# A change to a kernel

A Trainium2 kernel in raw Bass. Each change is traced through the code before it is run; then its result is given, and at the end why.

## The inputs

From the reference program:

~~~python
kernel_name = 'mk_conv_preact_d4_conv_nchw2048_r2_3e54d6'
~~~

The reference program's inputs, by name, type and shape:

~~~text
x: float32 [4, 1024, 32, 32]
L0_conv_cfc_w: float32 [1024, 3]
L0_conv_bn_w: float32 [1024]
L0_conv_bn_b: float32 [1024]
L1_conv_cfc_w: float32 [1024, 3]
L1_conv_bn_w: float32 [1024]
L1_conv_bn_b: float32 [1024]
L2_conv_cfc_w: float32 [1024, 3]
L2_conv_bn_w: float32 [1024]
L2_conv_bn_b: float32 [1024]
L3_conv_conv_w: float32 [1024, 1024, 1, 9]
L3_conv_conv_b: float32 [1024]
L3_conv_prelu_a: float32 []
~~~

## The kernel

This version passes the check below. Parts that the changes do not touch are left out, as marked.

~~~python
import concourse.bass as bass
from concourse import mybir
from contextlib import ExitStack
import itertools
def gated_norm_and_column_scan_kernel(nc, x_cols, w_t, gate_params, conv_bias, prelu_slope, out_cols):
    fp32 = mybir.dt.float32
    fp32r = mybir.dt.float32r
    bf16 = mybir.dt.bfloat16
    fp16 = mybir.dt.float16
    i32 = mybir.dt.int32
    ALU = mybir.AluOpType
    ACT = mybir.ActivationFunctionType
    AX = mybir.AxisListType
    P, CT, COLS, NH = x_cols.shape
    N = 4
    H = NH // N
    C = CT * P
    PIX = H * COLS
    LAYERS = gate_params.shape[1]
    GROUP = C // 32
    NSTAT = 3
    MEDIAN_RANK = C * NSTAT // 2 - 1
    GN_EPS = 1e-5
# ... lines 24 to 26 left out
    BN_DIV = 1.0 / (1.0 + 1e-5) ** 0.5
    HALF = C // 2
    STEPS = 2 * (COLS - 1)
# ... lines 30 to 35 left out
    TERMS = MARKED + 2
    VALUES = NSTAT * CT
    EACH = VALUES // SHARES // 2 * P
# ... lines 39 to 45 stand in the diff
            return ctx.enter_context(nc.sbuf_tensor(name, shape, dt))
        def pb(name, shape, dt=fp32):
            return ctx.enter_context(nc.psum_tensor(name, shape, dt))
        def sem(name):
            return ctx.enter_context(nc.semaphore(name))
        x_sb = sb("x_sb", [P, CT, COLS, NH])
# ... lines 52 to 61 left out
        a_scale = sb("a_scale", [P, N, CT])
        a_shift = sb("a_shift", [P, N, CT])
        g_scale = sb("g_scale", [P, N, CT])
        g_shift = sb("g_shift", [P, N, CT])
        bias = sb("bias", [P, CT])
        neg_bias = sb("neg_bias", [P, CT])
        slope = sb("slope", [P, 1])
        neg_slope = sb("neg_slope", [P, 1])
        scratch = ExitStack()
        def tmp(name, shape, dt=fp32):
            return scratch.enter_context(nc.sbuf_tensor(name, shape, dt))
        pilot = tmp("pilot", [P, N, CT])
        half_max = tmp("half_max", [P, 2, N, CT])
        last_max = tmp("last_max", [P, N])
# ... lines 76 to 78 left out
        cent = tmp("cent", [P, 1 + NSTAT, N, CT])
        grown = tmp("grown", [P, 2, N, CT])
        unit = tmp("unit", [P, N, NSTAT, CT])
        tall = tmp("tall", [P, N, NSTAT, CT])
        cube = tmp("cube", [P, N, NSTAT + 1, CT])
        below_flags = tmp("below_flags", [P, EACH], mybir.dt.uint8)
        params = tmp("params", [P, LAYERS, NSTAT + 2, CT])
# ... lines 86 to 105 left out
        rstd = tmp("rstd", [P, 2, N, CT])
        var = tmp("var", [P, 2, N, CT])
        t1 = tmp("t1", [P, 2, N, CT])
# ... lines 109 to 114 stand in the diff
        scaled = tmp("scaled", [P, N, CT])
        pulled = tmp("pulled", [P, N, CT])
        scratch.close()
# ... lines 118 to 135 left out
        ps_var = ps_second[:, 0:N * CT]
        ps_mid = ps_second[:, 64:64 + P]
        ps_med = ps_second[:, 256:256 + N]
        ps_lows = ps_second[:, 384:384 + N]
        ps_warm = ps_below[:, 0:512]
# ... lines 141 to 146 stand in the diff
        pairs_added = sem("pairs_added")
        pairs_read = sem("pairs_read")
        means_summed = sem("means_summed")
        pilot_ready = sem("pilot_ready")
# ... lines 151 to 156 stand in the diff
        w_hi_done = sem("w_hi_done")
        w_lo_done = sem("w_lo_done")
        dve_link = sem("dve_link")
# ... lines 160 to 164 left out
        unit_ready = sem("unit_ready")
# ... lines 166 to 212 left out
        def over_rows(v, cts=CT):
            return v[:, :, :].rearrange("p n c -> p c n").unsqueeze(3).broadcast_to([P, cts, N, H])
        def column(w, ct0=0, cts=CT):
            return x_sb[:, ct0:ct0 + cts, bass.ds(w, 1), :].rearrange("p c w m -> p c (w m)")
        def by_image(col):
# ... lines 218 to 223 stand in the diff
        ident_mean = pairs[:, 4 * C:4 * C + P]
        act_passes = 1 + N * CT
        def copies(k):
            pair = x_sb[:, k, COPY_COL:COPY_COL + 2, :].rearrange("p w m -> p (w m)")
            each = unit[:, :, k, :].rearrange("p n c -> p c n").unsqueeze(3).broadcast_to([P, CT, N, MARKS])
            return pair.rearrange("p (c n j) -> p c n j", n=N, j=MARKS), each
        def copied(t):
            return x_sb[:, t // 2, COPY_COL + t % 2, :]
        moves = stage[:, HALF:HALF + ROUNDS * TERMS].rearrange("p (k t) -> p k t", k=ROUNDS)
        moved = cells[:, 0:TERMS]
        last_moved = tall[:, :, :, :].rearrange("p n k c -> p (n k c)")[:, 0:2 * N * (MARKS + 1)]            .rearrange("p (u n j) -> p u n j", u=2, n=N)
        ps_halves = [ps_values[:, r * 512:r * 512 + EACH] for r in range(2)]
        act_signs = stage[:, 0:EACH // 2].bitcast(bf16)
        stage_col = stage[:, :].rearrange("p (c m) -> p c m", c=CT)
        @block.sync
# ... lines 239 to 248 stand in the diff
            sp.dma_start(stage_col, x_cols[:, :, COLS - 1, :]).then_inc(x_again, 16)
            with sp.Fori(0, COLS - 2) as b:
                w = COLS - 1 - b
                sp.compute_val(w)
                sp.wait_ge(out_ready, b + 1)
                sp.dma_start(stage_col, x_cols[:, :, bass.ds(w - 1, 1), :].rearrange("p c w m -> p c (w m)"))\
                    .then_inc(x_again, 16)
                sp.dma_start(out_cols[bass.ds(w, 1)].rearrange("w p (c m) -> p c (w m)", c=CT), column(w))\
                    .then_inc(out_stored, 16)
            sp.wait_ge(out_ready, COLS - 1)
            sp.dma_start(out_cols[1].rearrange("p (c m) -> p c m", c=CT), column(1)).then_inc(out_stored, 16)
            for q in range(4):
                pair = slice(2 * q, 2 * q + 2)
                sp.wait_ge(column_added, (STEPS - 1) * 4 + q + 5)
                sp.dma_start(out_cols[0].rearrange("p (c m) -> p c m", c=CT)[:, pair, :], column(0, 2 * q, 2))\
                    .then_inc(out_stored, 16)
            sp.wait_ge(out_stored, (COLS + 3) * 16)
        @block.gpsimd
        def _(pool):
# ... lines 268 to 327 left out
            for k in range(ROUNDS - 1):
                pool.tensor_scalar(moves[:, k, 0:MARKED].rearrange("p (n j) -> p n j", n=N),
                                   own[:, 0:N].unsqueeze(2).broadcast_to([P, N, MARKS]), STEP[k], 0.0,
# ... lines 331 to 360 stand in the diff
            pool.wait_ge(off_ready, 1)
            pool.tensor_tensor(off, off, cent[:, 1, :, :], ALU.add).then_inc(off_ready, 1)
            pool.wait_ge(off_ready, 2)
            pool.tensor_tensor(off_square, off, off, ALU.mult).then_inc(off_ready, 1)
            pool.wait_ge(consts_ready, CONSTS)
            w_thirds = iter(range(W_THIRDS))
            def split_low():
                for q in itertools.islice(w_thirds, 1):
# ... lines 369 to 374 stand in the diff
                pool.wait_ge(spread_high, layer + 1)
                split_low()
# ... lines 377 to 387 stand in the diff
            def plane_sum(plane, func, out, **affine):
                nonlocal passes
                if passes >= 2:
# ... lines 391 to 394 left out
            def plane_of(n, ct):
                return x_sb[:, ct, :, n * H:(n + 1) * H]
            for ct in range(CT):
                act.wait_ge(pilot_ready, ct + 1)
                act.activation(mean_div[:, :, ct], pilot[:, :, ct], ACT.Copy, scale=-PIX ** -0.5 / H).then_inc(act_shift_done, 1)
# ... lines 400 to 405 stand in the diff
            w_tiles = iter(range(CT))
            def split_high(count):
                for ct in itertools.islice(w_tiles, count):
                    act.wait_ge(w_loaded[ct], 16)
                    act.activation(w_hi[:, ct, :], w_raw[:, ct, :], ACT.Copy).then_inc(w_hi_done, 1)
            def count_signs(layer, k):
                with nc.allow_low_precision(reason="whole numbers up to 384 are exact in float16"):
                    act.activation(act_signs, ps_halves[0], ACT.Sign, bias=moves[:, k, MARKED:MARKED + 1], scale=-1.0,
# ... lines 414 to 417 left out
            for layer in range(LAYERS):
                act.wait_ge(unit_ready, 2 * layer + 1)
# ... lines 420 to 426 left out
                    act.wait_ge(act_counted, layer * ROUNDS + k)
                    count_signs(layer, k)
                act.wait_ge(logits_ready, layer + 1)
# ... lines 430 to 436 stand in the diff
                act.activation(act_buf[:, half], ps_prod[c if bank is None else bank][:, half], ACT.Copy)                    .then_inc(raw_copied, 1)
            def biased_sides(i, c, r):
                act.wait_ge(transposed, i * 4 + (2 * c + r + 1))
                for j in range(2):
                    ct = 4 * c + 2 * r + j
                    last = act.activation(act_buf[:, (2 * r + j) * P:(2 * r + j + 1) * P],
                                          ps_turn[r][:, j * P:(j + 1) * P], ACT.Identity,
                                          bias=bias[:, ct:ct + 1])
                last.then_inc(biased, 1)
                for j in range(2):
                    ct = 4 * c + 2 * r + j
                    last = act.activation(ps_below[:, r * 512 + j * P:r * 512 + (j + 1) * P],
                                          ps_turn[r][:, j * P:(j + 1) * P], ACT.Relu,
                                          bias=neg_bias[:, ct:ct + 1], scale=-1.0)
                last.then_inc(negated, 1)
# ... lines 452 to 469 left out
            for j in range(2):
                part = slice((2 + j) * P, (3 + j) * P)
                act.activation(act_buf[:, part], ps_prod[0][:, part], ACT.Copy).then_inc(raw_copied, 1)
            for j in range(2):
                act.wait_ge(transposed, final * 4 + 4 + j)
                act.activation(ps_below[:, 512 + j * P:512 + (j + 1) * P], ps_last_below[j], ACT.Relu,
                               bias=neg_bias[:, CT - 2 + j:CT - 1 + j], scale=-1.0).then_inc(negated, 1)
        @block.tensor
        def _(pe):
            def keep_warm(count, bank):
                for _ in range(count):
                    pe.matmul(bank[:, :], ones_bf[:, :], ones_bf[:, :].unsqueeze(1).broadcast_to([P, 4, P]), start=True, stop=True)
            pe.wait_ge(scale_ready, 1)
            for b in range(2):
                pe.wait_ge(x_loaded[0][b], 16)
                for w in range(b * COLS // 2, (b + 1) * COLS // 2):
                    last = pe.matmul(ps_sums[0], ident_mean, x_sb[:, 0, w, :], start=(w == 0), stop=(w == COLS - 1))
                last.then_inc(pairs_read, 1)
            added = 0
            for ct in range(1, CT):
                if ct >= 2:
                    pe.wait_ge(means_summed, ct - 1)
                for b in range(2):
                    parts = 2 if ct == CT - 1 and b == 1 else 1
                    for part in range(parts):
                        added += 1
                        pe.wait_ge(pairs_added, added)
                        for w in range(part * COLS // 8, COLS // 4 if part == parts - 1 else COLS // 8):
                            last = pe.matmul(ps_sums[ct % 2], ident_mean, pair_sums[:, ct % 2, b, w, :],
                                             start=(b == 0 and w == 0), stop=(b == 1 and w == COLS // 4 - 1))
                    last.then_inc(pairs_read, 1)
# ... lines 501 to 503 left out
            for layer in range(LAYERS + 1):
                pe.wait_ge(means_asked, layer + 1)
                if layer == 0:
                    pe.matmul(ps_means, group_ones[:, :], cent[:, 1, :, :].rearrange(flat), start=True, stop=True)\
                        .then_inc(means_given, 1)
                    keep_warm(2, ps_warm)
                    pe.wait_ge(vars_asked, 1)
                    pe.matmul(ps_var, group_ones[:, :], cent[:, 0, :, :].rearrange(flat), start=True, stop=True)\
                        .then_inc(vars_given, 1)
                else:
                    pe.matmul(ps_means, group_ones[:, :], gated_mean[:, :, :].rearrange(flat), start=False, stop=True)\
                        .then_inc(means_given, 1)
                    pe.wait_ge(vars_asked, layer + 1)
                    pe.matmul(ps_var, group_ones[:, :], grown[:, 0, :, :].rearrange(flat), start=True, stop=True)\
# ... lines 518 to 526 stand in the diff
                    elif t == 2:
                        pe.wait_ge(act_copied, layer + 1)
                    elif t == 4:
                        pe.wait_ge(pool_copied, layer + 1)
                    last = pe.transpose(ps_halves[t // NSTAT][:, t % NSTAT * P:(t % NSTAT + 1) * P], copied(t), ident[:, :])
                    if t == NSTAT - 1:
                        last.then_inc(spread_low, 1)
                last.then_inc(spread_high, 1)
                def over_lanes(counts, k):
                    return counts[:, k:k + 1].broadcast_to([P, P])
                for k in range(ROUNDS - 1):
                    keep_warm(4, ps_warm)
# ... lines 539 to 544 left out
                both = "p u n j -> p (u n j)"
                pe.matmul(ps_last, ones_bf[:, :], next_rank[:, :, :, :].rearrange(both), start=True, stop=False)
                firsts = ident[:, 0:MARKED].rearrange("p (n j) -> p n j", n=N)[:, :, 0]
                pe.wait_ge(thr_ready, layer * (ROUNDS - 1) + k)
                pe.matmul(ps_lows, moves[:, k, MARKED:MARKED + 1].broadcast_to([P, P]), firsts, start=True, stop=True)\
                    .then_inc(lows_given, 1)
                pe.wait_ge(act_counted, layer * ROUNDS + k + 1)
                pe.matmul(ps_last, over_lanes(balance, k), last_once[:, :, :, :].rearrange(both), start=False, stop=False)
                pe.wait_ge(dve_counted, layer * ROUNDS + k + 1)
                pe.matmul(ps_last, over_lanes(below, k), last_twice[:, :, :, :].rearrange(both), start=False, stop=True)\
                    .then_inc(floors_ready, 1)
                keep_warm(7, ps_warm)
                pe.wait_ge(tops_ready, layer + 1)
                pe.transpose(ps_mid[0:2 * N, 0:P], tops[:, :], ident[:, :]).then_inc(tops_turned, 1)
                keep_warm(1, ps_warm)
                pe.wait_ge(median_ready, layer + 1)
                pe.matmul(ps_med, middle[:, 0:1].broadcast_to([2 * N, P]), fold[:, :], start=True, stop=True)\
                    .then_inc(median_spread, 1)
                pe.matmul(ps_means, group_ones[:, :], cent[:, 1, :, :].rearrange(flat), start=True, stop=False)
                keep_warm(8, ps_warm)
            pe.wait_ge(w_lo_done, W_THIRDS)
            for _ in range(WARM_UPS):
                pe.matmul(ps_warm, w_hi[:, 0, 0:P], w_hi[:, 0, 0:HALF], start=True, stop=True)
            def unit_products(c, k, between=None, part=None, low=None):
                cols = slice(0, HALF) if part is None else slice(part * 256, part * 256 + 256)
                out = ps_prod[0 if part else c][:, cols]
                w_cols = slice(c * HALF + cols.start, c * HALF + cols.stop)
# ... lines 572 to 585 left out
            def turn(r, copies):
                pe.wait_ge(raw_copied, copies)
                for j in range(2):
                    q = 2 * r + j
                    last = pe.transpose(ps_turn[r][:, j * P:(j + 1) * P], act_buf[:, q * P:(q + 1) * P], ident[:, :])
                last.then_inc(transposed, 1)
            def scan_step(i):
# ... lines 593 to 602 left out
                for k in range(4, CT):
                    if k % 2 == 0:
                        pe.wait_ge(state_ready, i * 4 + (k // 2 + 1))
                    last = unit_products(0, k)
                last.then_inc(product_done, 1)
# ... lines 608 to 610 left out
                for k in range(4, CT):
                    last = unit_products(1, k)
                last.then_inc(product_done, 1)
            def first_step():
# ... lines 615 to 627 left out
                for k in range(6, CT):
                    last = unit_products(0, k)
                last.then_inc(product_done, 1)
# ... lines 631 to 633 left out
                for k in range(4, CT):
                    last = unit_products(1, k)
                last.then_inc(product_done, 1)
            def final_step(i):
# ... lines 638 to 647 left out
                for k in range(4, CT):
                    if k % 2 == 0:
                        pe.wait_ge(state_ready, i * 4 + (k // 2 + 1))
                    last = unit_products(0, k)
                last.then_inc(product_done, 1)
# ... lines 653 to 656 left out
                for k in range(6, CT):
                    last = unit_products(1, k, part=0)
                last.then_inc(product_done, 1)
# ... lines 660 to 662 left out
                for k in range(5, CT):
                    last = unit_products(1, k, part=1)
                last.then_inc(product_done, 1)
# ... lines 666 to 674 left out
        def _(dve):
            links = [0]
            def mark(ins):
                links[0] += 1
                ins.then_inc(dve_link, 1)
                return links[0]
            def after(count):
                dve.wait_ge(dve_link, count)
            def link(ins):
                after(mark(ins))
            unit_marks = [0]
            def root_seed(out, a):
                return mark(dve.tensor_scalar(out.bitcast(i32), a.bitcast(i32), -0.5, float(ROOT_SEED), ALU.mult, ALU.add))
            def root_ratio(v, u, a):
                return mark(dve.scalar_tensor_tensor(v, u, ROOT_SCALE, a, ALU.mult, ALU.mult))
            def root_quadratics(u, v):
                first = mark(dve.scalar_tensor_tensor(u, v, ROOT_FIRST[0], v, ALU.add, ALU.mult))
                return first, mark(dve.scalar_tensor_tensor(v, v, ROOT_SECOND[0], v, ALU.add, ALU.mult))
            def halfway(out, u, base):
                return dve.scalar_tensor_tensor(out, u, ROOT_FIRST[1], base, ALU.add, ALU.mult)
            def rooted(out, v, base):
                return dve.scalar_tensor_tensor(out, v, ROOT_SECOND[1], base, ALU.add, ALU.mult)
            group_var, plane_var = var[:, 0, :, :], var[:, 1, :, :]
            group_rstd, plane_rstd = rstd[:, 0, :, :], rstd[:, 1, :, :]
            def plane_tops(ct, cols, out):
                return dve.tensor_reduce(out, x_sb[:, ct, cols, :].rearrange("p w (n h) -> p n w h", n=N), AX.XY, ALU.max)
            def plane_pilot(ct):
                dve.tensor_reduce(pilot[:, :, ct], x_sb[:, ct, PILOT_COL, :].rearrange("p (n h) -> p n h", n=N), AX.X, ALU.add)\
                    .then_inc(pilot_ready, 1)
            def plane_means(ct):
                dve.wait_ge(pairs_read, 2 * ct + 2)
                return dve.tensor_reduce(cent[:, 1, :, ct], ps_sums[ct % 2].rearrange("p (n h) -> p n h", n=N), AX.X, ALU.add)
            for ct in range(CT):
                dve.wait_ge(x_loaded[ct][0], 16)
                plane_pilot(ct)
                plane_tops(ct, slice(0, COLS // 2), half_max[:, 0, :, ct])
# ... lines 711 to 734 stand in the diff
                dve.wait_ge(means_given, 1)
                means = ps_means.rearrange("p (n c) -> p n c", n=N)
                after(topped)
                dve.wait_ge(off_ready, 2)
                centred = mark(dve.tensor_tensor(cent[:, 1:3, :, :], cent[:, 1:3, :, :],
                                                 means.unsqueeze(1).broadcast_to([P, 2, N, CT]), ALU.subtract))
                dve.wait_ge(act_summed, act_passes)
                dve.wait_ge(off_ready, 3)
                raw = mark(dve.tensor_tensor(plane_var, squares_mean[:, :, :], off_square, ALU.subtract))
                after(centred)
                dve.tensor_tensor(t2[:, 0, :, :], cent[:, 1, :, :], cent[:, 1, :, :], ALU.mult)
                after(raw)
# ... lines 747 to 830 stand in the diff
                first, second = root_quadratics(one, two)
                after(first)
                if more:
                    begun = mark(halfway(tall[:, :, 0, :], one, tall[:, :, 0, :]))
                    next_begun = mark(halfway(tall[:, :, 1, :], one, tall[:, :, 1, :]))
                    after(max(begun, second))
                    unit_marks[0] = mark(rooted(unit[:, :, 0, :], two, tall[:, :, 0, :]))
                    after(next_begun)
                    rooted(unit[:, :, 1, :], two, tall[:, :, 1, :]).then_inc(unit_ready, 1)
                    begun = mark(halfway(tall[:, :, 2, :], one, tall[:, :, 2, :]))
                    after(unit_marks[0])
                    dve.tensor_copy(*copies(0)).then_inc(dve_copied, 1)
# ... lines 843 to 852 stand in the diff
                    after(max(begun, second))
# ... lines 854 to 859 stand in the diff
                for k in range(ROUNDS):
                    if k > 0:
                        dve.wait_ge(thr_ready, layer * (ROUNDS - 1) + k)
# ... lines 863 to 865 left out
                    if k < ROUNDS - 1:
                        if layer > 0 and k == 0:
                            dve.tensor_tensor(t1[:, 0, :, :], cent[:, 1, :, :], cent[:, 1, :, :], ALU.mult)
                        if layer > 0 and k == 1:
                            dve.scalar_tensor_tensor(t2[:, 0, :, :], cent[:, 3, :, :], (PIX - 1.0) / PIX,
                                                     cent[:, 3, :, :], ALU.mult, ALU.mult)
                        if layer > 0 and k == 2:
                            dve.tensor_tensor(cent[:, 0, :, :], t1[:, 0, :, :], t2[:, 0, :, :], ALU.add)
                        if k == 3:
                            dve.tensor_tensor(rooted_mean[:, :, :], cent[:, 1, :, :], group_rstd, ALU.mult)
# ... lines 876 to 880 left out
                link(dve.tensor_scalar(last_moves[:, :, :, MARKS], ps_lows.unsqueeze(1).broadcast_to([P, 2, N]),
                                       -STEP[-1], None, ALU.add))
                dve.wait_ge(floors_ready, layer + 1)
                link(dve.scalar_tensor_tensor(last_moved, ps_last.rearrange("p (u n j) -> p u n j", u=2, n=N),
                                              COUNT_LIMIT, last_moves[:, :, :, :], ALU.is_le, ALU.mult))
                link(dve.tensor_reduce(floors[:, :, :], last_moved, AX.X, ALU.add))
                each = values.unsqueeze(1).broadcast_to([P, 2, N, VALUES])
                link(dve.tensor_tensor(spread[:, :, :, :], each,
                                       floors[:, :, :].unsqueeze(3).broadcast_to([P, 2, N, VALUES]), ALU.is_lt))
                link(dve.scalar_tensor_tensor(spread[:, :, :, :], spread[:, :, :, :], -BIG, each,
                                              ALU.mult, ALU.subtract))
# ... lines 892 to 897 stand in the diff
            for layer in range(LAYERS):
# ... lines 899 to 912 stand in the diff
                dve.tensor_reduce(gate[:, :, :], cube[:, :, :, :].rearrange("p n k c -> p n c k"), AX.X, ALU.add)\
                    .then_inc(logits_ready, 1)
                dve.wait_ge(gates_ready, layer + 1)
            next_norm(LAYERS)
            def norm_column(w, count):
                dve.tensor_tensor(by_image(column(w)), by_image(column(w)), over_rows(g_scale), ALU.mult)\
                    .then_inc(norm_scaled, 1)
                dve.wait_ge(norm_scaled, count + 1)
# ... lines 921 to 926 left out
            def state_low(pair, ct0, nth):
                dve.wait_ge(hi_written, nth - 4)
                dve.tensor_tensor(s_lo[:, ct0:ct0 + 2, :], pair,
                                  s_hi[:, ct0:ct0 + 2, :].bitcast(fp32), ALU.subtract).then_inc(state_ready, 1)
            def last_pair(i, w):
                col = column(w, CT - 2, 2)
                above = stage_col[:, CT - 2:CT, :]
                for j in range(2):
                    dve.wait_ge(transposed, i * 4 + 4 + j)
                    dve.tensor_scalar(above[:, j, :], ps_last_above[j], bias[:, CT - 2 + j:CT - 1 + j], 0.0, ALU.add, ALU.max)\
# ... lines 937 to 942 left out
                dve.scalar_tensor_tensor(col, below, neg_slope[:, 0:1], col, ALU.mult, ALU.add).then_inc(column_added, 1)
            def scan_step(i, w, last=False):
                for c in range(2):
# ... lines 946 to 950 left out
                    def add_below(r):
# ... lines 952 to 955 left out
                        dve.scalar_tensor_tensor(col, below, neg_slope[:, 0:1], col, ALU.mult, ALU.add)\
# ... lines 957 to 960 left out
                    if last and c == 1:
# ... lines 962 to 964 left out
                    if not last:
# ... lines 966 to 970 left out
                    if not last:
                        state_high(column(w, 4 * c + 2, 2), 4 * c + 2, nth + 1)
                        state_low(column(w, 4 * c + 2, 2), 4 * c + 2, nth + 1)
            def gated_column(nth):
                dve.wait_ge(x_again, nth * 16)
                dve.tensor_tensor(by_image(stage_col), by_image(stage_col), over_rows(a_scale), ALU.mult)\
                    .then_inc(out_scaled, 1)
                dve.wait_ge(out_scaled, nth)
                dve.tensor_tensor(by_image(stage_col), by_image(stage_col), over_rows(a_shift), ALU.add)\
# ... lines 980 to 984 left out
            def first_state(ct0, cts, shifted, nth, high=None):
                part = slice(ct0, ct0 + cts)
                scale, shift = (v[:, :, part].rearrange("p n c -> p c n").unsqueeze(3)
                                .broadcast_to([P, cts, N, H]) for v in (g_scale, g_shift))
                link(dve.tensor_tensor(by_image(stage_col[:, part, :]), by_image(column(0, ct0, cts)), scale, ALU.mult))
# ... lines 990 to 995 left out
                return dve.tensor_tensor(s_lo[:, part, :], stage_col[:, part, :],
                                         s_hi[:, part, :].bitcast(fp32), ALU.subtract)
# ... lines 998 to 1009 left out
            link(dve.tensor_tensor(both_scale[:, :, :], g_scale[:, :, :], a_scale[:, :, :], ALU.add))
# ... lines 1011 to 1015 left out
            link(dve.tensor_tensor(both_shift[:, :, :], g_shift[:, :, :], a_shift[:, :, :], ALU.add))
# ... lines 1017 to 1019 left out
            with dve.Fori(3, COLS - 2) as i:
# ... lines 1021 to 1023 left out
            dve.wait_ge(norm_ready, COLS - 1)
            scan_step(COLS - 2, COLS - 1)
            gated_column(1)
            output_column(COLS - 1, 1, 4 * COLS)
            with dve.Fori(0, COLS - 2) as b:
                w = COLS - 2 - b
                dve.compute_val(w)
                scan_step(b + (COLS - 1), w)
                gated_column(b + 2)
                output_column(w, b + 2, (b + COLS) * 4 + 4)
            dve.wait_ge(first_gated, 1)
            scan_step(STEPS - 1, 0, last=True)
def kernel(x, L0_conv_cfc_w, L0_conv_bn_w, L0_conv_bn_b, L1_conv_cfc_w, L1_conv_bn_w, L1_conv_bn_b,
# ... lines 1037 to 1042 left out
    p, ct = 128, c // 128
    x_cols = np.ascontiguousarray(x.reshape(n, ct, p, h, w).transpose(2, 1, 4, 0, 3)).reshape(p, ct, w, n * h)
# ... lines 1045 to 1051 left out
    bias = np.ascontiguousarray(by_tile(L3_conv_conv_b)[:, 0, :])
    slope = np.asarray(L3_conv_prelu_a).reshape(1)
    nc = bacc.Bacc("TRN2", target_bir_lowering=False, num_devices=1)
    arrays = {"x_cols": x_cols, "w_t": w_t, "gates": gates, "conv_bias": bias, "prelu_slope": slope}
# ... lines 1056 to 1061 left out
~~~

## The check

Each version is built for the chip and then run in the instruction-level simulator with its race detector on. The run must end, and the outputs must be finite and agree with the reference within bounds. A version can fail by a data race, a semaphore race, a deadlock, NaN or inf, wrong values, a read of memory that it has not written, or a refusal by the build. The simulator fills memory that was never written with NaN and refuses most reads of bytes that still belong to an earlier tile.

## Change 1, to the kernel above

~~~diff
--- before.py
+++ after.py
@@ -39,7 +39,7 @@
     COUNT_LIMIT = 2 * MEDIAN_RANK + 0.5 - SHARES * EACH
     BIG = 1e30
     COPY_COL = COLS - 4
-    WARM_UPS = 12
+    WARM_UPS = 10
     ctx = ExitStack()
     with ctx:
         def sb(name, shape, dt=fp32):
@@ -109,6 +109,7 @@
         t2 = tmp("t2", [P, 2, N, CT])
         gate = tmp("gate", [P, N, CT])
         grow = tmp("grow", [P, N, CT])
+        shifted_by = tmp("shifted_by", [P, N, CT])
         rooted_mean = tmp("rooted_mean", [P, N, CT])
         gated_mean = tmp("gated_mean", [P, N, CT])
         pull = tmp("pull", [P, N, CT])
@@ -141,6 +142,7 @@
         ps_last_below = [ps_group[:, 0:P], ps_second[:, 0:P]]
         ps_last_above = [t[:, 0:P] for t in ps_turn]
         x_loaded = [[sem(f"x_loaded{ct}_{b}") for b in range(2)] for ct in range(CT)]
+        x_last_loaded = sem("x_last_loaded")
         act_summed = sem("act_summed")
         act_shift_done = sem("act_shift_done")
         scale_ready = sem("scale_ready")
@@ -151,6 +153,7 @@
         off_ready = sem("off_ready")
         params_loaded = sem("params_loaded")
         folded = sem("folded")
+        signs_ready = sem("signs_ready")
         masks_started = sem("masks_started")
         masks_ready = sem("masks_ready")
         w_loaded = [sem(f"w_loaded{ct}") for ct in range(CT)]
@@ -218,6 +221,7 @@
             return col.rearrange("p c (n h) -> p c n h", n=N)
         waste = [t[:, :].rearrange("p (w h) -> p w h", w=COLS) for t in (ps_prods, ps_turns)]
         PILOT_COL = COLS // 4
+        LAST_COL = 3 * COLS // 4
         off, off_square = apart[:, 0, :, :], apart[:, 1, :, :]
         ps_sums = [ps_below[:, r * 512:r * 512 + NH] for r in range(2)]
         pair_sums = pairs[:, 0:4 * C].rearrange("p (r b w m) -> p r b w m", r=2, b=2, w=COLS // 4)
@@ -239,10 +243,14 @@
         def _(sp):
             for ct in range(CT):
                 for b in range(2):
-                    cols = slice(b * COLS // 2, (b + 1) * COLS // 2)
+                    cols = slice(b * COLS // 2, LAST_COL if ct == CT - 1 and b == 1 else (b + 1) * COLS // 2)
                     sp.dma_start(x_sb[:, ct, cols, :], x_cols[:, ct, cols, :]).then_inc(x_loaded[ct][b], 16)
+            sp.dma_start(x_sb[:, CT - 1, LAST_COL:COLS, :], x_cols[:, CT - 1, LAST_COL:COLS, :]).then_inc(x_last_loaded, 16)
             for ct in range(CT):
                 sp.dma_start(w_raw[:, ct, :], w_t[:, ct, :]).then_inc(w_loaded[ct], 16)
+            sp.dma_start(params[:, :, :, :], gate_params).then_inc(params_loaded, 16)
+            sp.dma_start(bias[:, :], conv_bias).then_inc(params_loaded, 16)
+            sp.dma_start(slope[:, :], prelu_slope.partition_broadcast(P)).then_inc(params_loaded, 16)
             sp.wait_ge(spread_high, LAYERS)
             sp.dma_start(x_sb[:, :, COPY_COL:COLS, :], x_cols[:, :, COPY_COL:COLS, :]).then_inc(x_back, 16)
             sp.wait_ge(state_ready, 4)
@@ -331,30 +339,20 @@
                                    ALU.mult, ALU.add).then_inc(consts_ready, 1)
                 pool.tensor_scalar(moves[:, k, MARKED + 1:TERMS], places[:, 0:1], STEP[k + 1] - STEP[k], 0.0,
                                    ALU.mult, ALU.add).then_inc(consts_ready, 1)
-            def pair_add(ct, b, w0, count):
-                lower, upper = (slice(COLS // 4 * q + w0, COLS // 4 * q + w0 + count) for q in (2 * b, 2 * b + 1))
-                pool.tensor_tensor(pair_sums[:, ct % 2, b, w0:w0 + count, :], x_sb[:, ct, lower, :], x_sb[:, ct, upper, :],
-                                   ALU.add).then_inc(pairs_added, 1)
+            def pair_add(ct, b, w0, lower, upper, count):
+                pool.tensor_tensor(pair_sums[:, ct % 2, b, w0:w0 + count, :], x_sb[:, ct, lower:lower + count, :],
+                                   x_sb[:, ct, upper:upper + count, :], ALU.add).then_inc(pairs_added, 1)
             for ct in range(1, CT):
                 for b in range(2):
                     pool.wait_ge(x_loaded[ct][b], 16)
                     if ct >= 3:
                         pool.wait_ge(pairs_read, 2 * (ct - 2) + b + 1)
                     if ct == CT - 1 and b == 1:
-                        pair_add(ct, b, 0, COLS // 8)
-                        pair_add(ct, b, COLS // 8, COLS // 8)
+                        pair_add(ct, b, 0, COLS // 2, 5 * COLS // 8, COLS // 8)
+                        pool.wait_ge(x_last_loaded, 16)
+                        pair_add(ct, b, COLS // 8, LAST_COL, 7 * COLS // 8, COLS // 8)
                     else:
-                        pair_add(ct, b, 0, COLS // 4)
-            pool.wait_ge(params_loaded, 48)
-            pool.tensor_scalar(neg_bias[:, :], bias[:, :], -1.0, 0.0, ALU.mult, ALU.add).then_inc(folded, 1)
-            pool.tensor_scalar(neg_slope[:, :], slope[:, :], -1.0, 0.0, ALU.mult, ALU.add).then_inc(folded, 1)
-            for layer in range(LAYERS):
-                pool.tensor_scalar(params[:, layer, NSTAT, :], params[:, layer, NSTAT, :], BN_DIV, 0.0,
-                                   ALU.mult, ALU.add).then_inc(folded, 1)
-                pool.wait_ge(folded, 2 * layer + 3)
-                pool.tensor_tensor(params[:, layer, 0:NSTAT, :], params[:, layer, 0:NSTAT, :],
-                                   params[:, layer, NSTAT, :].unsqueeze(1).broadcast_to([P, NSTAT, CT]),
-                                   ALU.mult).then_inc(folded, 1)
+                        pair_add(ct, b, 0, b * COLS // 2, b * COLS // 2 + COLS // 4, COLS // 4)
             pool.wait_ge(pilot_ready, CT)
             pool.tensor_scalar(off, pilot[:, :, :], -1.0 / H, 0.0, ALU.mult, ALU.add).then_inc(off_ready, 1)
             pool.wait_ge(means_asked, 1)
@@ -369,6 +367,18 @@
                     pool.wait_ge(w_hi_done, q // 3 + 1)
                     pool.tensor_tensor(w_third(w_lo, q), w_third(w_raw, q), w_third(w_hi, q).bitcast(fp32), ALU.subtract)\
                         .then_inc(w_lo_done, 1)
+            def fold_params():
+                pool.wait_ge(params_loaded, 48)
+                for layer in range(LAYERS):
+                    pool.tensor_scalar(params[:, layer, NSTAT, :], params[:, layer, NSTAT, :], BN_DIV, 0.0,
+                                       ALU.mult, ALU.add).then_inc(folded, 1)
+                pool.tensor_scalar(neg_bias[:, :], bias[:, :], -1.0, 0.0, ALU.mult, ALU.add).then_inc(signs_ready, 1)
+                pool.tensor_scalar(neg_slope[:, :], slope[:, :], -1.0, 0.0, ALU.mult, ALU.add).then_inc(signs_ready, 1)
+                pool.wait_ge(folded, LAYERS)
+                for layer in range(LAYERS):
+                    pool.tensor_tensor(params[:, layer, 0:NSTAT, :], params[:, layer, 0:NSTAT, :],
+                                       params[:, layer, NSTAT, :].unsqueeze(1).broadcast_to([P, NSTAT, CT]),
+                                       ALU.mult).then_inc(folded, 1)
             for layer in range(LAYERS):
                 pool.wait_ge(unit_ready, 2 * layer + 2)
                 pool.tensor_copy(*copies(2)).then_inc(pool_copied, 1)
@@ -377,11 +387,10 @@
                 for k in range(1, ROUNDS):
                     pool.wait_ge(thr_ready, layer * (ROUNDS - 1) + k)
                     split_low()
+                if layer == 0:
+                    fold_params()
         @block.scalar
         def _(act):
-            act.dma_start(params[:, :, :, :], gate_params).then_inc(params_loaded, 16)
-            act.dma_start(bias[:, :], conv_bias).then_inc(params_loaded, 16)
-            act.dma_start(slope[:, :], prelu_slope.partition_broadcast(P)).then_inc(params_loaded, 16)
             act.wait_ge(masks_ready, 2)
             act.activation(ps_prods[0:2 * N, 0:1], ones[0:2 * N, 0:1], ACT.Sigmoid).then_inc(act_summed, 1)
             passes = 1
@@ -400,6 +409,8 @@
                 act.wait_ge(act_shift_done, ct + 1)
                 for b in range(2):
                     act.wait_ge(x_loaded[ct][b], 16)
+                if ct == CT - 1:
+                    act.wait_ge(x_last_loaded, 16)
                 for n in range(N):
                     plane_sum(plane_of(n, ct), ACT.Square, squares_mean[:, n, ct:ct + 1], scale=PIX ** -0.5,
                               bias=mean_div[:, n, ct:ct + 1])
@@ -430,7 +441,7 @@
                 act.activation(gate[:, :, :], gate[:, :, :], ACT.Sigmoid).then_inc(gates_ready, 1)
                 split_high(3)
             act.wait_ge(params_loaded, 48)
-            act.wait_ge(folded, 2)
+            act.wait_ge(signs_ready, 2)
             def copy_raw(i, c, r, bank=None):
                 half = slice(r * 256, r * 256 + 256)
                 act.wait_ge(column_added, i * 4 + (2 * c + r + 3))
@@ -518,9 +529,7 @@
                         .then_inc(vars_given, 1)
                 if layer == LAYERS:
                     break
-                if layer > 0:
-                    keep_warm(6, ps_warm)
-                keep_warm(8, ps_warm)
+                keep_warm(10 if layer > 0 else 8, ps_warm)
                 for t in range(2 * NSTAT):
                     if t == 0:
                         pe.wait_ge(dve_copied, layer + 1)
@@ -711,24 +720,21 @@
                 if ct > 0:
                     plane_means(ct - 1).then_inc(means_summed, 1)
                 dve.wait_ge(x_loaded[ct][1], 16)
-                last = plane_tops(ct, slice(COLS // 2, 7 * COLS // 8 if ct == CT - 1 else COLS), half_max[:, 1, :, ct])
-            link(last)
+                last = plane_tops(ct, slice(COLS // 2, LAST_COL if ct == CT - 1 else COLS), half_max[:, 1, :, ct])
+            lowered = mark(last)
+            dve.wait_ge(x_last_loaded, 16)
+            rest = mark(plane_tops(CT - 1, slice(LAST_COL, COLS), last_max[:, :]))
+            after(lowered)
             halves = mark(dve.tensor_tensor(cent[:, 2, :, :], half_max[:, 0, :, :], half_max[:, 1, :, :], ALU.max))
+            after(max(rest, halves))
+            topped = mark(dve.tensor_tensor(cent[:, 2, :, CT - 1], cent[:, 2, :, CT - 1], last_max[:, :], ALU.max))
             plane_means(CT - 1).then_inc(means_asked, 1)
-            rest = mark(plane_tops(CT - 1, slice(7 * COLS // 8, COLS), last_max[:, :]))
-            after(halves)
-            after(rest)
-            topped = mark(dve.tensor_tensor(cent[:, 2, :, CT - 1], cent[:, 2, :, CT - 1], last_max[:, :], ALU.max))
             def layer_constants():
                 dve.memset(a_scale[:, :, :], 1.0)
                 dve.memset(a_shift[:, :, :], 0.0)
                 dve.wait_ge(masks_ready, MASKS)
                 dve.wait_ge(consts_ready, CONSTS)
-                dve.wait_ge(params_loaded, 48)
-                dve.wait_ge(folded, 2 * LAYERS + 2)
                 added = mark(dve.tensor_tensor(fold[:, :], ident[0:2 * N, 0:N], ident[0:2 * N, N:2 * N], ALU.add))
-                dve.tensor_copy(cube[:, :, NSTAT, :],
-                                params[:, 0, NSTAT + 1, :].unsqueeze(1).broadcast_to([P, N, CT]))
                 after(added)
                 dve.tensor_scalar(fold[:, :], fold[:, :], -0.5, None, ALU.mult)
             def first_norm():
@@ -747,84 +753,96 @@
                 link(dve.tensor_scalar(plane_var, plane_var, PIX / (PIX - 1.0), 1e-30, ALU.mult, ALU.max))
                 dve.scalar_tensor_tensor(cent[:, 0, :, :], plane_var, (PIX - 1.0) / PIX, t2[:, 0, :, :],
                                          ALU.mult, ALU.add).then_inc(vars_asked, 1)
+                u, v, plane_u, plane_v = t1[:, 0, :, :], t2[:, 0, :, :], t1[:, 1, :, :], t2[:, 1, :, :]
+                plane_seeded = root_seed(plane_rstd, plane_var)
                 dve.tensor_scalar(pull[:, :, :], means, -1.0, None, ALU.mult)
-                layer_constants()
+                after(plane_seeded)
+                plane_squared = mark(dve.tensor_tensor(plane_u, plane_rstd, plane_rstd, ALU.mult))
+                dve.tensor_tensor(cent[:, 3, :, :], plane_var, plane_rstd, ALU.mult)
+                after(plane_squared)
+                plane_ratio = root_ratio(plane_v, plane_u, plane_var)
                 dve.wait_ge(vars_given, 1)
-                link(dve.tensor_scalar(group_var.rearrange("p n c -> p (n c)"), ps_var, GN_EPS, None, ALU.add))
-                both = "p a n c -> p (a n c)"
-                out, a, u, v = (t[:, :, :, :].rearrange(both) for t in (rstd, var, t1, t2))
-                after(root_seed(out, a))
-                squared = mark(dve.tensor_tensor(u, out, out, ALU.mult))
+                added = mark(dve.tensor_scalar(group_var.rearrange("p n c -> p (n c)"), ps_var, GN_EPS, None, ALU.add))
+                after(plane_ratio)
+                plane_first, plane_second = root_quadratics(plane_u, plane_v)
+                after(added)
+                seeded = root_seed(group_rstd, group_var)
+                after(plane_first)
+                plane_begun = mark(halfway(cent[:, 3, :, :], plane_u, cent[:, 3, :, :]))
+                after(seeded)
+                squared = mark(dve.tensor_tensor(u, group_rstd, group_rstd, ALU.mult))
                 dve.tensor_tensor(tall[:, :, 0:2, :].rearrange("p n k c -> p k n c"), cent[:, 1:3, :, :],
                                   group_rstd.unsqueeze(1).broadcast_to([P, 2, N, CT]), ALU.mult)
                 after(squared)
-                ratio = root_ratio(v, u, a)
-                dve.tensor_tensor(cent[:, 3, :, :], plane_var, plane_rstd, ALU.mult)
+                ratio = root_ratio(v, u, group_var)
+                plane_rooted = mark(rooted(cent[:, 3, :, :], plane_v, cent[:, 3, :, :]))
                 after(ratio)
                 first, second = root_quadratics(u, v)
                 after(first)
-                begun = mark(halfway(tall[:, :, 0, :], t1[:, 0, :, :], tall[:, :, 0, :]))
-                next_begun = mark(halfway(tall[:, :, 1, :], t1[:, 0, :, :], tall[:, :, 1, :]))
-                plane_begun = mark(halfway(cent[:, 3, :, :], t1[:, 1, :, :], cent[:, 3, :, :]))
+                begun = mark(halfway(tall[:, :, 0, :], u, tall[:, :, 0, :]))
+                next_begun = mark(halfway(tall[:, :, 1, :], u, tall[:, :, 1, :]))
                 after(max(begun, second))
-                unit_marks[0] = mark(rooted(unit[:, :, 0, :], t2[:, 0, :, :], tall[:, :, 0, :]))
-                group_begun = mark(halfway(group_rstd, t1[:, 0, :, :], group_rstd))
+                unit_marks[0] = mark(rooted(unit[:, :, 0, :], v, tall[:, :, 0, :]))
                 after(next_begun)
-                rooted(unit[:, :, 1, :], t2[:, 0, :, :], tall[:, :, 1, :]).then_inc(unit_ready, 1)
-                after(max(plane_begun, group_begun))
-                rooted(cent[:, 3, :, :], t2[:, 1, :, :], cent[:, 3, :, :])
-                link(rooted(group_rstd, t2[:, 0, :, :], group_rstd))
-                dve.tensor_tensor(unit[:, :, 2, :], cent[:, 3, :, :], group_rstd, ALU.mult).then_inc(unit_ready, 1)
+                rooted(unit[:, :, 1, :], v, tall[:, :, 1, :]).then_inc(unit_ready, 1)
+                group_begun = mark(halfway(group_rstd, u, group_rstd))
                 after(unit_marks[0])
                 dve.tensor_copy(*copies(0)).then_inc(dve_copied, 1)
+                after(group_begun)
+                link(rooted(group_rstd, v, group_rstd))
+                dve.tensor_tensor(unit[:, :, 2, :], cent[:, 3, :, :], group_rstd, ALU.mult).then_inc(unit_ready, 1)
+                layer_constants()
             def next_norm(layer):
                 by_two = grow[:, :, :].unsqueeze(1).broadcast_to([P, 2, N, CT])
                 more = layer < LAYERS
                 dve.tensor_tensor(gated_mean[:, :, :], gate[:, :, :], rooted_mean[:, :, :], ALU.mult).then_inc(means_asked, 1)
                 link(dve.tensor_tensor(grow[:, :, :], gate[:, :, :], group_rstd, ALU.mult))
                 done = mark(dve.scalar_tensor_tensor(grown[:, 0, :, :], grow[:, :, :], 1.0, cent[:, 0, :, :], ALU.add, ALU.mult))
-                dve.tensor_tensor(pulled[:, :, :], pull[:, :, :], grow[:, :, :], ALU.mult)
+                pulled_by = pulled if more else shifted_by
+                pulling = mark(dve.tensor_tensor(pulled_by[:, :, :], pull[:, :, :], grow[:, :, :], ALU.mult))
                 after(done)
                 dve.scalar_tensor_tensor(grown[:, 0, :, :], grow[:, :, :], 1.0, grown[:, 0, :, :], ALU.add, ALU.mult)\
                     .then_inc(vars_asked, 1)
-                if more:
-                    dve.scalar_tensor_tensor(grown[:, 1, :, :], grow[:, :, :], 1.0, cent[:, 1, :, :], ALU.add, ALU.mult)
-                shrunk = mark(dve.tensor_tensor(scaled[:, :, :], a_scale[:, :, :], grow[:, :, :], ALU.mult))
-                if more:
-                    dve.scalar_tensor_tensor(cent[:, 2:4, :, :], by_two, 1.0, cent[:, 2:4, :, :], ALU.add, ALU.mult)
+                after(pulling)
+                grew = mark(dve.tensor_tensor(pull[:, :, :], pull[:, :, :], pulled_by[:, :, :], ALU.add))
                 dve.wait_ge(means_given, layer + 1)
                 squares, means = (t.rearrange("p (n c) -> p n c", n=N) for t in (ps_var, ps_means))
                 one, two = t1[:, 0, :, :], t2[:, 0, :, :]
                 done = mark(dve.tensor_scalar(two, means, 1.0, None, ALU.mult))
-                after(shrunk)
-                dve.tensor_tensor(pull[:, :, :], pull[:, :, :], pulled[:, :, :], ALU.add)
+                if more:
+                    unshifted = mark(dve.scalar_tensor_tensor(grown[:, 1, :, :], grow[:, :, :], 1.0, cent[:, 1, :, :],
+                                                              ALU.add, ALU.mult))
+                else:
+                    shrunk = mark(dve.tensor_tensor(scaled[:, :, :], a_scale[:, :, :], grow[:, :, :], ALU.mult))
                 after(done)
                 done = mark(dve.scalar_tensor_tensor(one, two, -1.0, two, ALU.mult, ALU.mult))
+                dve.tensor_tensor(pull[:, :, :], pull[:, :, :], means, ALU.subtract)
                 if more:
-                    dve.tensor_tensor(cent[:, 1, :, :], grown[:, 1, :, :], means, ALU.subtract)
-                else:
-                    dve.tensor_tensor(a_scale[:, :, :], a_scale[:, :, :], scaled[:, :, :], ALU.add)
+                    dve.scalar_tensor_tensor(cent[:, 2:4, :, :], by_two, 1.0, cent[:, 2:4, :, :], ALU.add, ALU.mult)
                 after(done)
                 dve.wait_ge(vars_given, layer + 1)
                 done = mark(dve.scalar_tensor_tensor(group_var, one, GN_EPS, squares, ALU.add, ALU.add))
                 if more:
-                    dve.tensor_tensor(cent[:, 2, :, :], cent[:, 2, :, :], means, ALU.subtract)
+                    after(unshifted)
+                    dve.tensor_tensor(cent[:, 1, :, :], grown[:, 1, :, :], means, ALU.subtract)
                 else:
-                    dve.tensor_tensor(a_shift[:, :, :], a_shift[:, :, :], pulled[:, :, :], ALU.add)
+                    after(shrunk)
+                    dve.tensor_tensor(a_scale[:, :, :], a_scale[:, :, :], scaled[:, :, :], ALU.add)
                 after(done)
                 done = root_seed(group_rstd, group_var)
-                dve.tensor_tensor(pull[:, :, :], pull[:, :, :], means, ALU.subtract)
+                if more:
+                    dve.tensor_tensor(cent[:, 2, :, :], cent[:, 2, :, :], means, ALU.subtract)
                 after(done)
                 squared = mark(dve.tensor_tensor(one, group_rstd, group_rstd, ALU.mult))
                 if more:
-                    dve.tensor_tensor(tall[:, :, 0:2, :].rearrange("p n k c -> p k n c"), cent[:, 1:3, :, :],
-                                      group_rstd.unsqueeze(1).broadcast_to([P, 2, N, CT]), ALU.mult)
+                    dve.tensor_tensor(tall[:, :, 2, :], cent[:, 3, :, :], group_rstd, ALU.mult)
                 else:
                     dve.tensor_tensor(scaled[:, :, :], a_scale[:, :, :], group_rstd, ALU.mult)
                 after(squared)
                 ratio = root_ratio(two, one, group_var)
                 if more:
-                    dve.tensor_tensor(tall[:, :, 2, :], cent[:, 3, :, :], group_rstd, ALU.mult)
+                    dve.tensor_tensor(tall[:, :, 0:2, :].rearrange("p n k c -> p k n c"), cent[:, 1:3, :, :],
+                                      group_rstd.unsqueeze(1).broadcast_to([P, 2, N, CT]), ALU.mult)
                 else:
                     dve.tensor_tensor(pulled[:, :, :], pull[:, :, :], group_rstd, ALU.mult)
                 after(ratio)
@@ -843,10 +861,11 @@
                     after(begun)
                     rooted(unit[:, :, 2, :], two, tall[:, :, 2, :]).then_inc(unit_ready, 1)
                     group_begun = mark(halfway(group_rstd, one, group_rstd))
+                    shrunk = mark(dve.tensor_tensor(scaled[:, :, :], a_scale[:, :, :], grow[:, :, :], ALU.mult))
+                    dve.tensor_tensor(a_shift[:, :, :], a_shift[:, :, :], pulled[:, :, :], ALU.add)
+                    after(max(group_begun, shrunk))
+                    rooted(group_rstd, two, group_rstd)
                     dve.tensor_tensor(a_scale[:, :, :], a_scale[:, :, :], scaled[:, :, :], ALU.add)
-                    dve.tensor_tensor(a_shift[:, :, :], a_shift[:, :, :], pulled[:, :, :], ALU.add)
-                    after(group_begun)
-                    link(rooted(group_rstd, two, group_rstd))
                 else:
                     begun = mark(halfway(scaled[:, :, :], one, scaled[:, :, :]))
                     next_begun = mark(halfway(pulled[:, :, :], one, pulled[:, :, :]))
@@ -854,6 +873,7 @@
                     rooted(g_scale[:, :, :], two, scaled[:, :, :])
                     after(next_begun)
                     link(rooted(g_shift[:, :, :], two, pulled[:, :, :]))
+                    dve.tensor_tensor(a_shift[:, :, :], a_shift[:, :, :], shifted_by[:, :, :], ALU.add)
             def median(layer):
                 values = unit[:, :, :, :].rearrange("p n k c -> p n (k c)")
                 dve.wait_ge(spread_high, layer + 1)
@@ -892,6 +912,9 @@
                 dve.tensor_reduce(tops[:, :].rearrange("p (u n) -> p u n", u=2),
                                   spread[:, :, :, :], AX.X, ALU.max)\
                     .then_inc(tops_ready, 1)
+                dve.wait_ge(params_loaded, 48)
+                dve.tensor_copy(cube[:, :, NSTAT, :],
+                                params[:, layer, NSTAT + 1, :].unsqueeze(1).broadcast_to([P, N, CT]))
                 dve.wait_ge(tops_turned, layer + 1)
                 dve.tensor_reduce(middle[:, :], ps_mid[0:2 * N, 0:P], AX.X, ALU.max).then_inc(median_ready, 1)
                 dve.wait_ge(median_spread, layer + 1)
@@ -899,14 +922,13 @@
                 if layer == 0:
                     first_norm()
                 else:
-                    dve.tensor_copy(cube[:, :, NSTAT, :],
-                                    params[:, layer, NSTAT + 1, :].unsqueeze(1).broadcast_to([P, N, CT]))
                     next_norm(layer)
                 median(layer)
                 flat = "p n k c -> p n (k c)"
                 link(dve.tensor_tensor(tall[:, :, :, :].rearrange(flat), unit[:, :, :, :].rearrange(flat),
                                        ps_med.unsqueeze(2).broadcast_to([P, N, VALUES]), ALU.subtract))
                 dve.tensor_tensor(cube[:, :, 0:NSTAT, :], tall[:, :, :, :], tall[:, :, :, :], ALU.mult)
+                dve.wait_ge(folded, 2 * LAYERS)
                 weights = params[:, layer, 0:NSTAT, :].unsqueeze(1).broadcast_to([P, N, NSTAT, CT])
                 link(dve.tensor_tensor(tall[:, :, :, :], tall[:, :, :, :], weights, ALU.mult))
                 link(dve.tensor_tensor(cube[:, :, 0:NSTAT, :], cube[:, :, 0:NSTAT, :], tall[:, :, :, :], ALU.mult))
~~~

### Trace

1. The diff in order.
 - `WARM_UPS` goes from 12 to 10.
 - A new scratch tile `shifted_by` [P, N, CT] is added.
 - New semaphores are `x_last_loaded` and `signs_ready`. A new constant is `LAST_COL`.
 - SP: the last plane's second half splits at `LAST_COL`, and the parameter DMAs move here from ACT.
 - Pool: `pair_add` takes explicit columns. Folding moves to the end of layer 0, with the sign flips on `signs_ready`.
 - ACT waits `x_last_loaded`, and later `signs_ready` 2.
 - PE: the warm counts change.
 - DVE: the last maxima, `layer_constants`, `first_norm`, `next_norm`, the `cube` constant and the `folded` wait are all reordered.

2. Loading. With COLS = 32, `LAST_COL` is 24. For ct = 7, b = 1 the first DMA brings columns 16–23 and the new one 24–31. Does every reader of 24–31 wait?
 - ACT has `act.wait_ge(x_last_loaded, 16)` before its squares.
 - DVE waits before `plane_tops(CT - 1, slice(LAST_COL, COLS)...)`, and its earlier reduction stops at 24.
 - Pool adds 16–19 to 20–23, waits, then adds 24–27 to 28–31.
 - PE reads raw columns of plane 0 only; otherwise it reads `pair_sums` after `pairs_added`.
 All 16 columns enter the sum once, and the two parts fill w 0–3 and 4–7 as PE consumes them. Closed.

3. The maxima. `halves` follows `after(lowered)`. `topped` follows `after(max(rest, halves))`, so `last_max` and `cent[:, 2]` are complete. `centred` keeps `after(topped)`. The `cent[:, 1]` written by `plane_means` increments `means_asked`, and PE answers it with `means_given`, which DVE awaits.

4. `first_norm`, plane chain. The marks follow issue order on a FIFO engine, so a wait on a later mark covers an earlier unmarked write, as with `g_scale` before the link on `g_shift`.
 - The product into `cent[:, 3]` precedes `plane_ratio`; `halfway` runs after `plane_first`, which is later still.
 - `plane_rooted` follows `after(squared)`, marked after `plane_begun` and `plane_second`.
 - The group chain uses `t1[:, 0]` and `t2[:, 0]`, the plane chain index 1, so the temporaries do not mix.
 - `tall` precedes the `ratio` mark and is read after it.
 - `unit[:, :, 2]` follows the link on `group_rstd`.
 `unit_ready` reaches 1 after `unit[:, :, 1]` and 2 after `unit[:, :, 2]`, matching ACT's 2*layer+1 and Pool's 2*layer+2.

5. `dve_copied` now fires before `layer_constants`, whose wait for `masks_ready` used to precede it. Does PE still see `ident` before its first transpose? PE has waited `vars_asked`; DVE raised that after `off_ready` 3 from Pool, whose constant work stands earlier in its program. PE also used `ident_mean` after `scale_ready`. The writer of `ident` lies in omitted lines, so the exact semaphore cannot be shown. The Trainium skill's GPSIMD page warns that Pool instructions are not barriers between cores for a following Pool read, but that a completion wait does count; several completion chains stand here. No printed line shows an unordered access. `fold` is finished before `median_ready`, which PE awaits.

6. `next_norm`, middle layer.
 - `pulled` is read after `pulling`, and `grew` precedes `done` for `two`, so `pull - means` reads the sum.
 - `cent[:, 1]` waits `unshifted`.
 - The `cent[:, 2:4]` scale precedes the `group_var` mark, waited before `cent[:, 2] - means`.
 - That subtraction precedes `squared`, waited before `tall[:, :, 0:2]`.
 - `tall[:, :, 2]` reads `cent[:, 3]`, covered by the seed's mark.
 - `begun` reads tiles 0 and 1 after `first`, issued behind them.
 `rooted(group_rstd, ...)` has lost its link. Its next printed reader is `rooted_mean` at k = 3, after `thr_ready` waits behind rounds whose counts DVE issued after that write. This closes it.
 Moving `pull - means` ahead of `vars_given` makes it read `ps_means` while PE writes `ps_var`; `ps_var` is in `ps_second`, and the means were already given. `means` is next rewritten after the median's end, behind DVE's own semaphores.

7. Last layer. `pulled_by` is `shifted_by`, because `pulled` is reused for `pull * group_rstd`. The final `a_shift + shifted_by` follows the link on `g_shift`. It is unmarked; are later reads of `a_shift` ordered? `norm_column` increments `norm_scaled` on a later DVE instruction and waits for it, and `first_state` links as well, before `both_shift`. `a_scale` plus `scaled` waits `shrunk`; `scaled` is overwritten only after the seed's mark. The shift uses the old `pull` times `grow`, as before. Growth is 128 bytes of scratch.

8. Folding. Pool scales LAYERS rows, flips signs on another semaphore, waits `folded` LAYERS, then multiplies; total 2*LAYERS, which DVE awaits before `weights`. `cube[:, :, NSTAT]` takes row NSTAT+1 after `params_loaded` 48; the fold does not write that row. The count 48 is the total of three DMAs. `neg_bias` is awaited by ACT through `signs_ready`. `neg_slope` is read by DVE on `below` values that ACT produces after that wait, so it is covered transitively.

9. Could Pool reach `fold_params` only after ACT's gates, while the gates wait on `folded`? In layer 0 Pool runs `split_low` ROUNDS times, each waiting `w_hi_done` q // 3 + 1. If ROUNDS is 8, three tiles are needed. ACT's printed `split_high(3)` follows `gates_ready`, hence `logits_ready`, hence `folded`. A cycle closes unless ACT converts tiles earlier. Lines 420 to 426, between ACT's `unit_ready` wait and its counts, are left out, and `split_high` takes a count, which suits several calls. Splitting low parts inside the rounds also makes sense only with tiles converted beforehand. The printed lines do not establish the cycle.

10. Weighing. The loads, marks and arithmetic close on printed lines. The riskiest new dependence is `dve.wait_ge(folded, 2 * LAYERS)` against Pool's late fold; its remaining risk is a hang depending on unseen lines. The riskiest new access, ACT's read of columns 24–31, is closed by its `x_last_loaded` wait. The forecast is a pass, with deadlock as the main alternative.

Verdict before the run: it passes the check (chance of passing: 72 in 100).

### Result

The version passed the check.

## Why change 1 passed

A near version failed with a data race:

~~~text
RaceCondition: Single-core race (core 0)
READ(cent) without proper synchronization with prior op WRITE(cent) which is DVE instruction #111, but this READ is only synchronized with DVE instructions through #110.
Prior Instruction I-1784 : DVE TensorTensor out=[dt.float32@cent_set+64:[[128, 128], [1, 32]]] in=[dt.float32@cent_set+64:[[128, 128], [1, 32]], dt.float32@ps_group_set+32:[[512, 128], [1, 32]]] op=AluOpType.subtract 
Current Instruction I-1787 : DVE TensorTensor out=[dt.float32@tall_set:[[96, 128], [8, 2], [24, 4], [1, 8]]] in=[dt.float32@cent_set+32:[[128, 128], [1, 64]], dt.float32@rstd_set:[[64, 128], [0, 2], [1, 32]]] op=AluOpType.mult 
~~~

From that version to this one (the hunks that bear on the fault; 3 others are left out):

~~~diff
--- before.py
+++ after.py
@@ -831,12 +833,8 @@
                 if more:
                     dve.tensor_tensor(cent[:, 2, :, :], cent[:, 2, :, :], means, ALU.subtract)
-                else:
-                    after(pulling)
-                    dve.tensor_tensor(pull[:, :, :], pull[:, :, :], means, ALU.subtract)
                 after(done)
                 squared = mark(dve.tensor_tensor(one, group_rstd, group_rstd, ALU.mult))
                 if more:
-                    dve.tensor_tensor(tall[:, :, 0:2, :].rearrange("p n k c -> p k n c"), cent[:, 1:3, :, :],
-                                      group_rstd.unsqueeze(1).broadcast_to([P, 2, N, CT]), ALU.mult)
+                    dve.tensor_tensor(tall[:, :, 2, :], cent[:, 3, :, :], group_rstd, ALU.mult)
                 else:
                     dve.tensor_tensor(scaled[:, :, :], a_scale[:, :, :], group_rstd, ALU.mult)
@@ -844,5 +842,6 @@
                 ratio = root_ratio(two, one, group_var)
                 if more:
-                    dve.tensor_tensor(tall[:, :, 2, :], cent[:, 3, :, :], group_rstd, ALU.mult)
+                    dve.tensor_tensor(tall[:, :, 0:2, :].rearrange("p n k c -> p k n c"), cent[:, 1:3, :, :],
+                                      group_rstd.unsqueeze(1).broadcast_to([P, 2, N, CT]), ALU.mult)
                 else:
                     dve.tensor_tensor(pulled[:, :, :], pull[:, :, :], group_rstd, ALU.mult)
~~~

The riskiest place is the middle-layer product `tall[:, :, 0:2, :]`, which reads `cent[:, 1:3, :, :]` a few instructions after `cent[:, 2, :, :]` had `means` subtracted. That subtraction carries no mark. In the near version the product stood right after `squared`, behind only `after(done)`, where `done` is the `root_seed` mark issued before the subtraction.

The message shows this: the write at cent+64 (I-1784, DVE #111) is read by I-1787, which is synchronized only through #110, likely the seed.

This version puts `tall[:, :, 2, :]`, which needs only `cent[:, 3, :, :]`, in that slot. It moves the two-tile product behind `after(squared)` and `root_ratio`. `squared` is issued after the subtraction, so waiting for its mark covers it. `tall[:, :, 2, :]` is safe where it now stands: the `cent[:, 2:4, :, :]` scale was issued before the `group_var` mark, waited for before the seed.

The rule, a wait on a DVE mark covers the DVE instructions issued up to the awaited increment and nothing later, comes from the message. The VectorE page also says program order alone does not make a same-engine read-after-write safe. For its measured cases it adds that one intervening DVE op removes the staleness; `squared` intervened in the near version, so the page does not show that the chip would have read stale data there.

The trace in hindsight. The forecast was right. Step 6 decided it: "That subtraction precedes `squared`, waited before `tall[:, :, 0:2]`" is exactly the order the near version lacked, and its line on `cent[:, 3]` covers the operand moved the other way. Step 10 named ACT's read of columns 24–31 as the riskiest access; the near run points to the `cent` read instead. Step 5 rested on left-out lines for the writer of `ident`, and step 9 on left-out lines between ACT's `unit_ready` wait and its counts. The pass settles both for the simulator: no race on `ident` was reported, and the late fold behind `folded` did not deadlock. It does not settle the chip.

To carry over. When instructions on one engine are interleaved or swapped, check for each operand that the awaited mark was issued after its last unmarked write, not merely that some wait stands between.
